# A change to a kernel

A Trainium2 kernel in raw Bass. Each change is traced through the code before it is run; then its result is given, and at the end why.

## The inputs

The reference program's inputs, by name, type and shape:

~~~text
r_dense_features: float32 [512, 128]
ids: int32 [512, 26]
tbl_0: float32 [125000, 128]
tbl_1: float32 [1250, 128]
tbl_2: float32 [1250, 128]
tbl_3: float32 [12500, 128]
tbl_4: float32 [1250, 128]
tbl_5: float32 [12500, 128]
tbl_6: float32 [12500, 128]
tbl_7: float32 [1000, 128]
tbl_8: float32 [1250, 128]
tbl_9: float32 [1250, 128]
tbl_10: float32 [12500, 128]
tbl_11: float32 [1250, 128]
tbl_12: float32 [12500, 128]
tbl_13: float32 [12500, 128]
tbl_14: float32 [1000, 128]
tbl_15: float32 [12500, 128]
tbl_16: float32 [1250, 128]
tbl_17: float32 [1000, 128]
tbl_18: float32 [1250, 128]
tbl_19: float32 [1000, 128]
tbl_20: float32 [1000, 128]
tbl_21: float32 [12500, 128]
tbl_22: float32 [1000, 128]
tbl_23: float32 [1000, 128]
tbl_24: float32 [1000, 128]
tbl_25: float32 [1000, 128]
W_top1: float32 [607, 512]
b_top1: float32 [512]
W_top2: float32 [512, 256]
b_top2: float32 [256]
W_top3: float32 [256, 1]
~~~

## The kernel

This version passes the check below.

~~~python
import concourse.bass as bass
from concourse import mybir
from contextlib import ExitStack
BATCH = 512
D = 128
P = 128
ROWS = [125000, 1250, 1250, 12500, 1250, 12500, 12500, 1000, 1250, 1250, 12500, 1250, 12500,
        12500, 1000, 12500, 1250, 1000, 1250, 1000, 1000, 12500, 1000, 1000, 1000, 1000]
NUM_SPARSE = len(ROWS)
F = NUM_SPARSE + 1
H1, H2 = 512, 256
NT = BATCH // P
ONE_HOT = [7, 14, 17, 19, 20, 22, 23, 24]
GATHERED = [i for i in range(NUM_SPARSE) if i not in ONE_HOT]
ORDER = [0] + [i + 1 for i in ONE_HOT + GATHERED]
G0 = 1 + len(ONE_HOT)
KR = 125
C = ROWS[ONE_HOT[0]] // KR
GROUPS = [GATHERED[i:i + 4] for i in range(0, len(GATHERED), 4)]
NG = len(GATHERED)
AFTER_QUARTER = [[[0, 1], [2], [3, 4], []], [[0], [1], [2], [3]]]
Q = 32
SLOTS = 6
FOLDED = F - 1 - P // Q * SLOTS
G1 = 1 + FOLDED
NQ = 4
QS = P // NQ
PAIR = 2 * P
PARTS = SLOTS + 1
TABLE_RING = 3
SPLIT_RING = 3
OH_RING = 6
W1_ORDER = [SLOTS] + list(range(SLOTS))
ACT_CHUNKS = [[C - 1] if k % 2 == 0 else [3, C - 1] for k in range(len(ONE_HOT))]
def made_by_act(k, c):
    return sum(map(len, ACT_CHUNKS[:k])) + len([i for i in ACT_CHUNKS[k] if i < c])
def made_by_dve(k, c):
    return C * k + c - made_by_act(k, c)
def pair_rows():
    row = D
    for a in range(F):
        for b in range(a + 1, F):
            f, g = sorted((ORDER.index(a), ORDER.index(b)))
            if g < G1:
                yield F + f, g - 1, row
            else:
                yield Q * ((g - G1) // SLOTS) + f, (g - G1) % SLOTS, row
            row += 1
def dlrm_tower(nc, dense_t, idx_dram, oh_ids, tables, w1_dram, wd_dram, b1_dram, w2_dram, b2_dram, w3_dram, out):
    fp32 = mybir.dt.float32
    f32r = mybir.dt.float32r
    i32 = mybir.dt.int32
    ALU = mybir.AluOpType
    ACT = mybir.ActivationFunctionType
    ctx = ExitStack()
    with ctx:
        def sb(name, shape, dt=fp32):
            return ctx.enter_context(nc.sbuf_tensor(name, shape, dt))
        def sem(name):
            return ctx.enter_context(nc.semaphore(name))
        idx = sb("idx", [P, NT, NUM_SPARSE], i32)
        rows = sb("rows", [P, 2, NG, D])
        space = sb("space", [P, PARTS * H1])
        table = space[:, 0:TABLE_RING * C * D].rearrange("p (r n) -> p r n", r=TABLE_RING)
        w1 = space[:, :].rearrange("p (c n) -> p c n", c=PARTS)
        table_hi = sb("table_hi", [P, SPLIT_RING, C * D], f32r)
        table_lo = sb("table_lo", [P, SPLIT_RING, C * D], f32r)
        ids_all = sb("ids_all", [P, TABLE_RING, BATCH], i32)
        square = sb("square", [P, BATCH])
        one = sb("one", [P, 1])
        one_hot = sb("one_hot", [P, OH_RING, BATCH], f32r)
        row_no_i = sb("row_no_i", [P, C], i32)
        row_no = sb("row_no", [P, C])
        minus_row_no = sb("minus_row_no", [P, C])
        ident = sb("ident", [P, P])
        e_t = sb("e_t", [D, BATCH, Q])
        dense = sb("dense", [D, BATCH])
        dense_hi = sb("dense_hi", [D, BATCH], f32r)
        dense_lo = sb("dense_lo", [D, BATCH], f32r)
        z = sb("z", [P, SLOTS, P])
        z_hi = sb("z_hi", [P, SLOTS, PAIR], f32r)
        z_lo = sb("z_lo", [P, SLOTS, PAIR], f32r)
        w1_hi = sb("w1_hi", [P, PARTS, H1], f32r)
        w1_lo = sb("w1_lo", [P, PARTS, H1], f32r)
        w2 = sb("w2", [P, H1 // P, H2])
        w3 = sb("w3", [P, H2 // P])
        b1 = sb("b1", [P, H1 // P])
        b2 = sb("b2", [P, H2 // P])
        h1 = sb("h1", [P, H1 // P, PAIR])
        h2 = square[:, :].rearrange("p (m b) -> p m b", m=H2 // P)
        y = sb("y", [1, BATCH])
        ps = ctx.enter_context(nc.psum_tensor("ps", [P, 8 * 512], fp32))
        bank = ps[:, :].rearrange("p (k n) -> p k n", k=8)
        gram = ps[:, :].rearrange("p (k t n) -> p k t n", k=4, n=P)
        l1_bank = [4, 5, 0, 1]
        idx_in = sem("idx_in")
        dense_in = sem("dense_in")
        ids_in = [sem(f"ids_in{i}") for i in range(TABLE_RING)]
        table_in = [[sem(f"table_in{i}_{h}") for h in range(2)] for i in range(TABLE_RING)]
        w_in = sem("w_in")
        wd_in = sem("wd_in")
        w1_in = sem("w1_in")
        rows_in = [[sem(f"rows_in{t}_{q}") for q in range(len(GROUPS))] for t in range(NT)]
        cleared = sem("cleared")
        ident_ready = sem("ident_ready")
        iota_ready = sem("iota_ready")
        row_no_ready = sem("row_no_ready")
        pad_ready = sem("pad_ready")
        z_cleared = sem("z_cleared")
        copies_ready = sem("copies_ready")
        folded_act = sem("folded_act")
        folded_dve = sem("folded_dve")
        dense_ready = sem("dense_ready")
        dense_hi_ready = sem("dense_hi_ready")
        dense_lo_ready = sem("dense_lo_ready")
        w1_summed = sem("w1_summed")
        w1_hi_ready = sem("w1_hi_ready")
        w1_lo_ready = sem("w1_lo_ready")
        hi_ready = sem("hi_ready")
        lo_ready = sem("lo_ready")
        squared = sem("squared")
        one_hot_dve = sem("one_hot_dve")
        one_hot_act = sem("one_hot_act")
        one_hot_used = sem("one_hot_used")
        transposed = sem("transposed")
        table_kept = sem("table_kept")
        kept_act = sem("kept_act")
        kept_dve = sem("kept_dve")
        gram_done = sem("gram_done")
        z_act = sem("z_act")
        z_dve = sem("z_dve")
        z_hi_ready = sem("z_hi_ready")
        z_lo_ready = sem("z_lo_ready")
        h1_done = sem("h1_done")
        h1_act = sem("h1_act")
        h1_dve = sem("h1_dve")
        h2_done = sem("h2_done")
        h2_act = sem("h2_act")
        h2_dve = sem("h2_dve")
        y_done = sem("y_done")
        y_kept = sem("y_kept")
        stored = sem("stored")
        def half_cols(h):
            return slice(h * C // 2 * D, (h + 1) * C // 2 * D)
        def wait_groups(eng, n):
            eng.wait_ge(kept_act, (n + 1) // 2)
            if n >= 2:
                eng.wait_ge(kept_dve, n // 2)
        def group_places(t, q):
            f = G0 + 4 * q
            return e_t[:, t * P:(t + 1) * P, f:f + len(GROUPS[q])].rearrange("p b f -> p f b")
        def group_bank(t, q):
            k = q if t == 0 else 6 + (t * len(GROUPS) + q) % 2
            return bank[:, k, 0:P * len(GROUPS[q])].rearrange("p (f b) -> p f b", b=P)
        def take_interactions(copy, eng, folded, t, q, quadrants):
            i = NQ * t + q
            two_banks = gram[:, i % (2 * NQ) % 3, :, :]
            def take(s, j, rows, g0, n):
                b0 = QS * q + s
                return copy(z[Q * j:Q * j + rows, 0:n, b0:b0 + QS - 3:4].rearrange("p c t -> p t c"),
                            two_banks[Q * s:Q * s + rows, :, F * s + g0:F * s + g0 + n])
            for s in quadrants:
                take(s, 0, Q, 1, FOLDED).then_inc(folded, 1)
            for s in quadrants:
                for j in range(1, 4):
                    take(s, j, Q, G1 + SLOTS * j, SLOTS)
            if i == 0:
                eng.wait_ge(z_cleared, 1)
            eng.wait_ge(folded, len(quadrants) * (i + 1))
            for s in quadrants:
                last = take(s, 0, F, G1, SLOTS)
            return last
        def z_cols(t, q):
            b0 = QS * q
            return slice(b0, b0 + QS), slice(t % 2 * P + b0, t % 2 * P + b0 + QS)
        block = ctx.enter_context(nc.Block())
        @block.sync
        def _(sp):
            sp.dma_start(idx[:], idx_dram).then_inc(idx_in, 16)
            for k, f in enumerate(ONE_HOT):
                slot = k % TABLE_RING
                src = tables[f].rearrange("(p c) d -> p (c d)", p=KR)
                if k >= TABLE_RING:
                    sp.wait_ge(one_hot_dve, made_by_dve(k - TABLE_RING + 1, 0))
                    sp.wait_ge(one_hot_act, made_by_act(k - TABLE_RING + 1, 0))
                sp.dma_start(ids_all[:, slot, :], oh_ids[k:k + 1, :].partition_broadcast(P)).then_inc(ids_in[slot], 16)
                if k >= TABLE_RING:
                    sp.wait_ge(hi_ready, 2 * (k - TABLE_RING + 1))
                    sp.wait_ge(lo_ready, 2 * (k - TABLE_RING + 1))
                for h in range(2):
                    cols = half_cols(h)
                    sp.dma_start(table[0:112, slot, cols], src[0:112, cols]).then_inc(table_in[slot][h], 16)
                    sp.dma_start(table[112:KR, slot, cols], src[112:KR, cols]).then_inc(table_in[slot][h], 16)
                if k == 0:
                    sp.dma_start(dense[:], dense_t).then_inc(dense_in, 16)
            sp.dma_start(w2[:], w2_dram).then_inc(w_in, 16)
            sp.dma_start(w3[:], w3_dram).then_inc(w_in, 16)
            sp.dma_start(b1[:], b1_dram).then_inc(w_in, 16)
            sp.dma_start(b2[:], b2_dram).then_inc(w_in, 16)
            sp.dma_start(w1[:, SLOTS, :], wd_dram[0]).then_inc(wd_in, 16)
            sp.dma_start(h1[:, 0:2, :].rearrange("p n b -> p (n b)"), wd_dram[1]).then_inc(wd_in, 16)
            sp.wait_ge(hi_ready, 2 * len(ONE_HOT))
            sp.wait_ge(lo_ready, 2 * len(ONE_HOT))
            sp.dma_start(w1[:, 0:SLOTS, :], w1_dram).then_inc(w1_in, 16)
            sp.wait_ge(y_kept, NT // 2)
            sp.dma_start(out, y[:]).then_inc(stored, 16)
            sp.wait_ge(stored, 16)
        @block.gpsimd
        def _(pool):
            nc.gpsimd.iota(row_no_i[:], pattern=[[1, C]], base=0, channel_multiplier=C).then_inc(iota_ready, 1)
            nc.gpsimd.memset(ident[:], 0.0).then_inc(cleared, 1)
            pool.wait_ge(cleared, 1)
            nc.gpsimd.affine_select(out=ident[:], in_=ident[:], compare_op=ALU.not_equal, fill=1.0, base=0,
                                    pattern=[[-1, P]], channel_multiplier=1).then_inc(ident_ready, 1)
            pool.wait_ge(idx_in, 16)
            for t in range(NT):
                for n, f in enumerate(GATHERED):
                    if t >= 2 and n % 4 == 0:
                        pool.wait_ge(transposed, (t - 2) * len(GROUPS) + n // 4 + 1)
                    nc.gpsimd.indirect_dma_start(
                        out=rows[:, t % 2, n, :], out_offset=None, in_=tables[f],
                        in_offset=bass.IndirectOffsetOnAxis(ap=idx[:, t, f:f + 1], axis=0),
                    ).then_inc(rows_in[t][n // 4], 16)
        @block.vector
        def _(dve):
            nc.vector.memset(e_t[:, :, F + FOLDED:Q], 0.0).then_inc(pad_ready, 1)
            nc.vector.memset(z[0:Q, FOLDED:SLOTS, :], 0.0).then_inc(z_cleared, 1)
            dve.wait_ge(iota_ready, 1)
            nc.vector.tensor_copy(row_no[:], row_no_i[:]).then_inc(row_no_ready, 1)
            nc.vector.tensor_scalar(minus_row_no[:], row_no_i[:], -1.0, None, ALU.mult).then_inc(row_no_ready, 1)
            nc.vector.memset(one[:], 1.0).then_inc(row_no_ready, 1)
            dve.wait_ge(row_no_ready, 3)
            def table_rest(k, h):
                cols = half_cols(h)
                dve.wait_ge(hi_ready, 2 * k + h + 1)
                if k >= SPLIT_RING:
                    dve.wait_ge(one_hot_used, C * (k - SPLIT_RING + 1))
                nc.vector.tensor_tensor(table_lo[0:KR, k % SPLIT_RING, cols], table[0:KR, k % TABLE_RING, cols],
                                        table_hi[0:KR, k % SPLIT_RING, cols].bitcast(fp32), ALU.subtract
                                        ).then_inc(lo_ready, 1)
            for k in range(len(ONE_HOT)):
                for c in range(C):
                    if k == 0 and c == 2:
                        table_rest(0, 0)
                    if c == 3:
                        table_rest(k, 1)
                    if c == C - 1 and k + 1 < len(ONE_HOT):
                        table_rest(k + 1, 0)
                    if c in ACT_CHUNKS[k]:
                        continue
                    if c == 0:
                        dve.wait_ge(ids_in[k % TABLE_RING], 16 * (k // TABLE_RING + 1))
                    n = C * k + c
                    if n >= OH_RING:
                        dve.wait_ge(one_hot_used, n - OH_RING + 1)
                    nc.vector.tensor_scalar(one_hot[0:KR, n % OH_RING, :], ids_all[0:KR, k % TABLE_RING, :],
                                            row_no[0:KR, c:c + 1], None, ALU.is_equal).then_inc(one_hot_dve, 1)
            def keep_groups(t, qs):
                for q in qs:
                    n = t * len(GROUPS) + q
                    if n % 2:
                        dve.wait_ge(transposed, n + 1)
                        nc.vector.tensor_copy(group_places(t, q), group_bank(t, q)).then_inc(kept_dve, 1)
            def z_rest(i):
                cols, pair_cols = z_cols(i // NQ, i % NQ)
                dve.wait_ge(z_hi_ready, i + 1)
                nc.vector.tensor_tensor(z_lo[:, :, pair_cols], z[:, :, cols], z_hi[:, :, pair_cols].bitcast(fp32),
                                        ALU.subtract).then_inc(z_lo_ready, 1)
            keep_groups(0, range(len(GROUPS)))
            dve.wait_ge(dense_hi_ready, 1)
            nc.vector.tensor_tensor(dense_lo[:], dense[:], dense_hi[:].bitcast(fp32), ALU.subtract
                                    ).then_inc(dense_lo_ready, 1)
            dve.wait_ge(wd_in, 32)
            nc.vector.tensor_tensor(w1[:, SLOTS, :], w1[:, SLOTS, :], h1[:, 0:2, :].rearrange("p n b -> p (n b)"),
                                    ALU.add).then_inc(w1_summed, 1)
            for t in range(NT):
                for q in range(NQ):
                    i = NQ * t + q
                    dve.wait_ge(gram_done, i + 1)
                    if i >= NQ:
                        dve.wait_ge(z_hi_ready, i - NQ + 1)
                        dve.wait_ge(z_lo_ready, i - NQ + 1)
                    take_interactions(nc.vector.tensor_copy, dve, folded_dve, t, q, (0, 1)).then_inc(z_dve, 1)
                    if t < NT - 1:
                        keep_groups(t + 1, AFTER_QUARTER[t % 2][q])
                    if q or t % 2:
                        z_rest(i - 1)
                    if q == NQ - 1 and t % 2:
                        z_rest(i)
                    if i < PARTS:
                        c = W1_ORDER[i]
                        dve.wait_ge(w1_hi_ready, i + 1)
                        nc.vector.tensor_tensor(w1_lo[:, c, :], w1[:, c, :], w1_hi[:, c, :].bitcast(fp32),
                                                ALU.subtract).then_inc(w1_lo_ready, 1)
                if t % 2 == 0:
                    continue
                u = t // 2
                if u == 0:
                    dve.wait_ge(w_in, 16 * 4)
                for n in (1, 3):
                    dve.wait_ge(h1_done, 4 * u + n + 1)
                    nc.vector.tensor_scalar(h1[:, n, :], bank[:, l1_bank[n], 0:PAIR], b1[:, n:n + 1], 0.0,
                                            ALU.add, ALU.max).then_inc(h1_dve, 1)
                if t < NT - 1:
                    keep_groups(t + 1, range(4, len(GROUPS)))
                dve.wait_ge(h2_done, 2 * u + 2)
                nc.vector.tensor_scalar(h2[:, 1, :], bank[:, 3, 0:PAIR], b2[:, 1:2], 0.0, ALU.add, ALU.max
                                        ).then_inc(h2_dve, 1)
        @block.scalar
        def _(act):
            def keep_table(k):
                act.wait_ge(one_hot_used, C * (k + 1))
                nc.scalar.copy(e_t[:, :, 1 + k], bank[:, 6 + k % 2, :]).then_inc(table_kept, 1)
            def round_table(k, h):
                cols = half_cols(h)
                act.wait_ge(table_in[k % TABLE_RING][h], 32 * (k // TABLE_RING + 1))
                if k >= SPLIT_RING:
                    act.wait_ge(one_hot_used, C * (k - SPLIT_RING + 1))
                nc.scalar.copy(table_hi[0:KR, k % SPLIT_RING, cols], table[0:KR, k % TABLE_RING, cols]
                               ).then_inc(hi_ready, 1)
            def make_one_hot(k, c, half):
                made = made_by_act(k, c)
                if c == ACT_CHUNKS[k][0]:
                    act.wait_ge(ids_in[k % TABLE_RING], 16 * (k // TABLE_RING + 1))
                if made:
                    act.wait_ge(one_hot_act, made)
                nc.scalar.activation(square[0:KR, :], ids_all[0:KR, k % TABLE_RING, :], ACT.Square,
                                     bias=minus_row_no[0:KR, c:c + 1]).then_inc(squared, 1)
                if k + 1 < len(ONE_HOT):
                    for h in half:
                        round_table(k + 1, h)
                n = C * k + c
                if n >= OH_RING:
                    act.wait_ge(one_hot_used, n - OH_RING + 1)
                act.wait_ge(squared, made + 1)
                nc.scalar.activation(one_hot[0:KR, n % OH_RING, :], square[0:KR, :], ACT.Relu,
                                     bias=one[0:KR, :], scale=-2.0).then_inc(one_hot_act, 1)
            round_table(0, 0)
            round_table(0, 1)
            act.wait_ge(row_no_ready, 3)
            for k in range(len(ONE_HOT)):
                halves = [[0, 1]] if len(ACT_CHUNKS[k]) == 1 else [[0], [1]]
                for c, half in zip(ACT_CHUNKS[k], halves):
                    make_one_hot(k, c, half)
                if k >= 1:
                    keep_table(k - 1)
                if k == 2:
                    act.wait_ge(dense_in, 16)
                    nc.scalar.copy(e_t[:, :, 0], dense[:]).then_inc(dense_ready, 1)
                    nc.scalar.copy(e_t[:, :, F], dense[:]).then_inc(copies_ready, 1)
                if k == 4:
                    nc.scalar.copy(dense_hi[:], dense[:]).then_inc(dense_hi_ready, 1)
                    act.wait_ge(table_kept, 1)
                    nc.scalar.copy(e_t[:, :, F + 1], e_t[:, :, 1]).then_inc(copies_ready, 1)
            keep_table(len(ONE_HOT) - 1)
            def keep_groups(t, qs):
                for q in qs:
                    n = t * len(GROUPS) + q
                    if n % 2 == 0:
                        act.wait_ge(transposed, n + 1)
                        nc.scalar.copy(group_places(t, q), group_bank(t, q)).then_inc(kept_act, 1)
            keep_groups(0, range(len(GROUPS)))
            def round_weights(i):
                if i == 0:
                    act.wait_ge(w1_summed, 1)
                if i == 1:
                    act.wait_ge(w1_in, 16)
                c = W1_ORDER[i]
                nc.scalar.copy(w1_hi[:, c, :], w1[:, c, :]).then_inc(w1_hi_ready, 1)
            round_weights(0)
            for t in range(NT):
                for q in range(NQ):
                    i = NQ * t + q
                    act.wait_ge(gram_done, i + 1)
                    if i >= NQ:
                        act.wait_ge(z_hi_ready, i - NQ + 1)
                        act.wait_ge(z_lo_ready, i - NQ + 1)
                    take_interactions(nc.scalar.copy, act, folded_act, t, q, (2, 3)).then_inc(z_act, 1)
                    if t < NT - 1:
                        keep_groups(t + 1, AFTER_QUARTER[t % 2][q])
                    if i + 1 < PARTS:
                        round_weights(i + 1)
                    cols, pair_cols = z_cols(t, q)
                    act.wait_ge(z_act, i + 1)
                    act.wait_ge(z_dve, i + 1)
                    nc.scalar.copy(z_hi[:, :, pair_cols], z[:, :, cols]).then_inc(z_hi_ready, 1)
                if t % 2 == 0:
                    continue
                u = t // 2
                if u == 0:
                    act.wait_ge(w_in, 16 * 4)
                for n in (0, 2):
                    act.wait_ge(h1_done, 4 * u + n + 1)
                    nc.scalar.activation(h1[:, n, :], bank[:, l1_bank[n], 0:PAIR], ACT.Relu, bias=b1[:, n:n + 1]
                                         ).then_inc(h1_act, 1)
                if t < NT - 1:
                    keep_groups(t + 1, range(4, len(GROUPS)))
                act.wait_ge(h2_done, 2 * u + 1)
                nc.scalar.activation(h2[:, 0, :], bank[:, 2, 0:PAIR], ACT.Relu, bias=b2[:, 0:1]).then_inc(h2_act, 1)
                act.wait_ge(y_done, u + 1)
                nc.scalar.copy(y[:, u * PAIR:(u + 1) * PAIR], bank[0:1, 2, PAIR:2 * PAIR]).then_inc(y_kept, 1)
        @block.tensor
        def _(pe):
            def transpose_groups(t, qs):
                for q in qs:
                    n = t * len(GROUPS) + q
                    pe.wait_ge(rows_in[t][q], 16 * len(GROUPS[q]))
                    if t == 1 and q < 2:
                        pe.wait_ge(table_kept, len(ONE_HOT))
                    elif t:
                        wait_groups(pe, n - 1)
                    for i in range(len(GROUPS[q])):
                        last = nc.tensor.transpose(group_bank(t, q)[:, i, :], rows[:, t % 2, 4 * q + i, :], ident[:])
                    last.then_inc(transposed, 1)
            pe.wait_ge(ident_ready, 1)
            n = 0
            for k in range(len(ONE_HOT)):
                if k >= 2:
                    pe.wait_ge(table_kept, k - 1)
                for c in range(C):
                    if c in (0, C // 2):
                        pe.wait_ge(hi_ready, 2 * k + int(c > 0) + 1)
                        pe.wait_ge(lo_ready, 2 * k + int(c > 0) + 1)
                    if c in ACT_CHUNKS[k]:
                        pe.wait_ge(one_hot_act, made_by_act(k, c) + 1)
                    else:
                        pe.wait_ge(one_hot_dve, made_by_dve(k, c) + 1)
                    rows_c = slice(c * D, (c + 1) * D)
                    nc.tensor.matmul(bank[:, 6 + k % 2, :], table_hi[0:KR, k % SPLIT_RING, rows_c],
                                     one_hot[0:KR, n % OH_RING, :], start=c == 0, stop=False)
                    nc.tensor.matmul(bank[:, 6 + k % 2, :], table_lo[0:KR, k % SPLIT_RING, rows_c],
                                     one_hot[0:KR, n % OH_RING, :], start=False, stop=c == C - 1
                                     ).then_inc(one_hot_used, 1)
                    n += 1
                q = k - len(ONE_HOT) + len(GROUPS)
                if q >= 0:
                    transpose_groups(0, [q])
            for t in range(NT):
                u = t // 2
                wait_groups(pe, (t + 1) * len(GROUPS))
                if t == 0:
                    pe.wait_ge(pad_ready, 1)
                    pe.wait_ge(dense_ready, 1)
                    pe.wait_ge(copies_ready, FOLDED)
                for q in range(NQ):
                    i = t % 2 * NQ + q
                    if i >= 3:
                        pe.wait_ge(z_act, NQ * t + q - 2)
                        pe.wait_ge(z_dve, NQ * t + q - 2)
                    elif i == 1 and u:
                        pe.wait_ge(y_kept, u)
                    for g in range(QS // 4):
                        b0 = t * P + q * QS + 4 * g
                        last = nc.tensor.matmul(gram[:, i % 3, g, 0:4 * F],
                                                e_t[:, b0:b0 + 4, :].rearrange("p s f -> p (s f)"),
                                                e_t[:, b0:b0 + 4, 0:F], start=True, stop=True)
                    last.then_inc(gram_done, 1)
                    if t < NT - 1:
                        transpose_groups(t + 1, AFTER_QUARTER[t % 2][q])
                if t % 2 == 0:
                    continue
                cols = slice(u * PAIR, (u + 1) * PAIR)
                def layer1(n, weights, part, x, start=False, stop=False):
                    return nc.tensor.matmul(bank[:, l1_bank[n], 0:PAIR], weights[:, part, n * P:(n + 1) * P], x,
                                            start=start, stop=stop)
                if u == 0:
                    pe.wait_ge(dense_lo_ready, 1)
                    pe.wait_ge(w1_hi_ready, 1)
                    pe.wait_ge(w1_lo_ready, 1)
                pe.wait_ge(z_act, NQ * t + 3)
                pe.wait_ge(z_dve, NQ * t + 3)
                for n in range(H1 // P):
                    layer1(n, w1_hi, SLOTS, dense_hi[:, cols], start=True)
                    layer1(n, w1_hi, SLOTS, dense_lo[:, cols])
                    layer1(n, w1_lo, SLOTS, dense_hi[:, cols])
                if u == 0:
                    pe.wait_ge(w1_hi_ready, PARTS)
                    pe.wait_ge(w1_lo_ready, PARTS)
                pe.wait_ge(z_hi_ready, NQ * (t + 1))
                for n in range(H1 // P):
                    for c in range(SLOTS):
                        layer1(n, w1_hi, c, z_hi[:, c, :])
                        layer1(n, w1_lo, c, z_hi[:, c, :])
                    if n == 0:
                        pe.wait_ge(z_lo_ready, NQ * (t + 1))
                    for c in range(SLOTS):
                        last = layer1(n, w1_hi, c, z_lo[:, c, :], stop=c == SLOTS - 1)
                    last.then_inc(h1_done, 1)
                if t < NT - 1:
                    transpose_groups(t + 1, range(4, len(GROUPS)))
                for m in range(H2 // P):
                    for n in range(H1 // P):
                        if m == 0:
                            if n % 2 == 0:
                                pe.wait_ge(h1_act, 2 * u + n // 2 + 1)
                            else:
                                pe.wait_ge(h1_dve, 2 * u + n // 2 + 1)
                        last = nc.tensor.matmul(bank[:, 2 + m, 0:PAIR], w2[:, n, m * P:(m + 1) * P], h1[:, n, :],
                                                start=n == 0, stop=n == H1 // P - 1)
                    last.then_inc(h2_done, 1)
                y_row = bank[0:1, 2, PAIR:2 * PAIR]
                pe.wait_ge(h2_act, u + 1)
                nc.tensor.matmul(y_row, w3[:, 0:1], h2[:, 0, :], start=True, stop=False)
                pe.wait_ge(h2_dve, u + 1)
                nc.tensor.matmul(y_row, w3[:, 1:2], h2[:, 1, :], start=False, stop=True).then_inc(y_done, 1)
def kernel(**inputs):
    import numpy as np
    import concourse.bacc as bacc
    from concourse.bass_utils import run_bass_kernel_spmd
    ids = np.asarray(inputs["ids"])
    w1 = np.asarray(inputs["W_top1"])
    pairs = D + F * (F - 1) // 2
    w1_laid = np.zeros((P, SLOTS, H1), w1.dtype)
    for p, c, row in pair_rows():
        w1_laid[p, c] = w1[row]
    laid_out = {
        "dense_t": np.asarray(inputs["r_dense_features"]).T,
        "idx": ids.reshape(NT, P, NUM_SPARSE).transpose(1, 0, 2),
        "oh_ids": ids.T[ONE_HOT],
        "w1": w1_laid,
        "wd": np.stack([w1[0:D], w1[pairs:pairs + D]]),
        "b1": np.asarray(inputs["b_top1"]).reshape(H1 // P, P).T,
        "w2": np.asarray(inputs["W_top2"]).reshape(H1 // P, P, H2).transpose(1, 0, 2),
        "b2": np.asarray(inputs["b_top2"]).reshape(H2 // P, P).T,
        "w3": np.asarray(inputs["W_top3"]).reshape(H2 // P, P).T,
    }
    laid_out.update({f"tbl_{i}": inputs[f"tbl_{i}"] for i in range(NUM_SPARSE)})
    nc = bacc.Bacc("TRN2", target_bir_lowering=False, num_devices=1)
    arrays, dram = {}, {}
    for name, a in laid_out.items():
        a = np.ascontiguousarray(a)
        arrays[f"in_{name}"] = a
        dram[name] = nc.dram_tensor(f"in_{name}", a.shape, mybir.dt.from_np(a.dtype), kind="ExternalInput").ap()
    out = nc.dram_tensor("out_y", (1, BATCH), mybir.dt.float32, kind="ExternalOutput").ap()
    dlrm_tower(nc, dram["dense_t"], dram["idx"], dram["oh_ids"], [dram[f"tbl_{i}"] for i in range(NUM_SPARSE)],
               dram["w1"], dram["wd"], dram["b1"], dram["w2"], dram["b2"], dram["w3"], out)
    result = run_bass_kernel_spmd(nc, [arrays], core_ids=[0])
    return result.results[0]["out_y"].reshape(BATCH, 1)
~~~

## The check

Each version is built for the chip and then run in the instruction-level simulator with its race detector on. The run must end, and the outputs must be finite and agree with the reference within bounds. A version can fail by a data race, a semaphore race, a deadlock, NaN or inf, wrong values, a read of memory that it has not written, or a refusal by the build. The simulator fills memory that was never written with NaN and refuses most reads of bytes that still belong to an earlier tile.

## Change 1, to the kernel above

~~~diff
--- before.py
+++ after.py
@@ -30,7 +30,9 @@
 TABLE_RING = 3
 SPLIT_RING = 3
 OH_RING = 6
-W1_ORDER = [SLOTS] + list(range(SLOTS))
+EARLY = list(range(len(ONE_HOT) % TABLE_RING * C * D // H1, (len(ONE_HOT) % TABLE_RING + 1) * C * D // H1))
+LATE = [c for c in range(SLOTS) if c not in EARLY]
+W1_ORDER = [SLOTS] + EARLY + LATE
 ACT_CHUNKS = [[C - 1] if k % 2 == 0 else [3, C - 1] for k in range(len(ONE_HOT))]
 def made_by_act(k, c):
     return sum(map(len, ACT_CHUNKS[:k])) + len([i for i in ACT_CHUNKS[k] if i < c])
@@ -99,7 +101,8 @@
         table_in = [[sem(f"table_in{i}_{h}") for h in range(2)] for i in range(TABLE_RING)]
         w_in = sem("w_in")
         wd_in = sem("wd_in")
-        w1_in = sem("w1_in")
+        w1_early = sem("w1_early")
+        w1_late = sem("w1_late")
         rows_in = [[sem(f"rows_in{t}_{q}") for q in range(len(GROUPS))] for t in range(NT)]
         cleared = sem("cleared")
         ident_ready = sem("ident_ready")
@@ -199,9 +202,12 @@
             sp.dma_start(b2[:], b2_dram).then_inc(w_in, 16)
             sp.dma_start(w1[:, SLOTS, :], wd_dram[0]).then_inc(wd_in, 16)
             sp.dma_start(h1[:, 0:2, :].rearrange("p n b -> p (n b)"), wd_dram[1]).then_inc(wd_in, 16)
+            sp.wait_ge(hi_ready, 2 * (len(ONE_HOT) - 2))
+            sp.wait_ge(lo_ready, 2 * (len(ONE_HOT) - 2))
+            sp.dma_start(w1[:, EARLY[0]:EARLY[-1] + 1, :], w1_dram[:, EARLY[0]:EARLY[-1] + 1, :]).then_inc(w1_early, 16)
             sp.wait_ge(hi_ready, 2 * len(ONE_HOT))
             sp.wait_ge(lo_ready, 2 * len(ONE_HOT))
-            sp.dma_start(w1[:, 0:SLOTS, :], w1_dram).then_inc(w1_in, 16)
+            sp.dma_start(w1[:, LATE[0]:LATE[-1] + 1, :], w1_dram[:, LATE[0]:LATE[-1] + 1, :]).then_inc(w1_late, 16)
             sp.wait_ge(y_kept, NT // 2)
             sp.dma_start(out, y[:]).then_inc(stored, 16)
             sp.wait_ge(stored, 16)
@@ -273,6 +279,13 @@
             dve.wait_ge(wd_in, 32)
             nc.vector.tensor_tensor(w1[:, SLOTS, :], w1[:, SLOTS, :], h1[:, 0:2, :].rearrange("p n b -> p (n b)"),
                                     ALU.add).then_inc(w1_summed, 1)
+            def weights_rest(i):
+                c = W1_ORDER[i]
+                dve.wait_ge(w1_hi_ready, i + 1)
+                nc.vector.tensor_tensor(w1_lo[:, c, :], w1[:, c, :], w1_hi[:, c, :].bitcast(fp32),
+                                        ALU.subtract).then_inc(w1_lo_ready, 1)
+            for i in range(1 + len(EARLY)):
+                weights_rest(i)
             for t in range(NT):
                 for q in range(NQ):
                     i = NQ * t + q
@@ -287,11 +300,8 @@
                         z_rest(i - 1)
                     if q == NQ - 1 and t % 2:
                         z_rest(i)
-                    if i < PARTS:
-                        c = W1_ORDER[i]
-                        dve.wait_ge(w1_hi_ready, i + 1)
-                        nc.vector.tensor_tensor(w1_lo[:, c, :], w1[:, c, :], w1_hi[:, c, :].bitcast(fp32),
-                                                ALU.subtract).then_inc(w1_lo_ready, 1)
+                    if 1 <= i < PARTS - len(EARLY):
+                        weights_rest(i + len(EARLY))
                 if t % 2 == 0:
                     continue
                 u = t // 2
@@ -352,7 +362,6 @@
                     nc.scalar.copy(dense_hi[:], dense[:]).then_inc(dense_hi_ready, 1)
                     act.wait_ge(table_kept, 1)
                     nc.scalar.copy(e_t[:, :, F + 1], e_t[:, :, 1]).then_inc(copies_ready, 1)
-            keep_table(len(ONE_HOT) - 1)
             def keep_groups(t, qs):
                 for q in qs:
                     n = t * len(GROUPS) + q
@@ -360,14 +369,18 @@
                         act.wait_ge(transposed, n + 1)
                         nc.scalar.copy(group_places(t, q), group_bank(t, q)).then_inc(kept_act, 1)
             keep_groups(0, range(len(GROUPS)))
+            keep_table(len(ONE_HOT) - 1)
             def round_weights(i):
                 if i == 0:
                     act.wait_ge(w1_summed, 1)
                 if i == 1:
-                    act.wait_ge(w1_in, 16)
+                    act.wait_ge(w1_early, 16)
+                if i == 1 + len(EARLY):
+                    act.wait_ge(w1_late, 16)
                 c = W1_ORDER[i]
                 nc.scalar.copy(w1_hi[:, c, :], w1[:, c, :]).then_inc(w1_hi_ready, 1)
-            round_weights(0)
+            for i in range(1 + len(EARLY)):
+                round_weights(i)
             for t in range(NT):
                 for q in range(NQ):
                     i = NQ * t + q
@@ -378,8 +391,8 @@
                     take_interactions(nc.scalar.copy, act, folded_act, t, q, (2, 3)).then_inc(z_act, 1)
                     if t < NT - 1:
                         keep_groups(t + 1, AFTER_QUARTER[t % 2][q])
-                    if i + 1 < PARTS:
-                        round_weights(i + 1)
+                    if i + 1 + len(EARLY) < PARTS:
+                        round_weights(i + 1 + len(EARLY))
                     cols, pair_cols = z_cols(t, q)
                     act.wait_ge(z_act, i + 1)
                     act.wait_ge(z_dve, i + 1)
@@ -415,6 +428,9 @@
             pe.wait_ge(ident_ready, 1)
             n = 0
             for k in range(len(ONE_HOT)):
+                q = k - len(ONE_HOT) + len(GROUPS)
+                if q >= 0:
+                    transpose_groups(0, [q])
                 if k >= 2:
                     pe.wait_ge(table_kept, k - 1)
                 for c in range(C):
@@ -432,9 +448,6 @@
                                      one_hot[0:KR, n % OH_RING, :], start=False, stop=c == C - 1
                                      ).then_inc(one_hot_used, 1)
                     n += 1
-                q = k - len(ONE_HOT) + len(GROUPS)
-                if q >= 0:
-                    transpose_groups(0, [q])
             for t in range(NT):
                 u = t // 2
                 wait_groups(pe, (t + 1) * len(GROUPS))
@@ -467,9 +480,10 @@
                     pe.wait_ge(dense_lo_ready, 1)
                     pe.wait_ge(w1_hi_ready, 1)
                     pe.wait_ge(w1_lo_ready, 1)
-                pe.wait_ge(z_act, NQ * t + 3)
-                pe.wait_ge(z_dve, NQ * t + 3)
                 for n in range(H1 // P):
+                    if n % 2 == 0:
+                        pe.wait_ge(z_act, NQ * t + 2 + n // 2)
+                        pe.wait_ge(z_dve, NQ * t + 2 + n // 2)
                     layer1(n, w1_hi, SLOTS, dense_hi[:, cols], start=True)
                     layer1(n, w1_hi, SLOTS, dense_lo[:, cols])
                     layer1(n, w1_lo, SLOTS, dense_hi[:, cols])
~~~

### Trace

1. Hunks in diff order.
- Constants: `EARLY`, `LATE`, and a new `W1_ORDER`. They decide which parts of `space` are loaded early and which late, and the order in which they are rounded.
- Semaphores: `w1_in` becomes `w1_early` and `w1_late`.
- SP: an early DMA into `w1[:, EARLY]` behind `hi_ready`/`lo_ready` counts of 2 * 6, then a late DMA.
- DVE: `weights_rest(i)` runs for the first parts before the tile loop; the in-loop condition is shifted.
- ACT: `keep_table(len(ONE_HOT) - 1)` moves from before `keep_groups(0, ...)` to after it. `round_weights` has two waits and an early run; its in-loop index shifts.
- PE: `transpose_groups(0, [q])` moves from the end of table k's iteration to its start.
- PE: the layer 1 wait on `z_act`/`z_dve` is split between n = 0 and n = 2.

2. Constants. `ONE_HOT` has 8 tables and C = 1000 / 125 = 8. One table slot is C * D = 1024 columns, which is two parts of 512. `8 % 3 * 8 * 128 // 512` = 4 and `3 * 8 * 128 // 512` = 6, so `EARLY` = [4, 5], `LATE` = [0, 1, 2, 3] and `W1_ORDER` = [6, 4, 5, 0, 1, 2, 3]. `LATE` is contiguous, so the slice `LATE[0]:LATE[-1] + 1` is 0:4. The shapes agree on both sides of both DMAs.

3. Does the early DMA overwrite a table still in use? Parts 4 and 5 are columns 2048 to 3071, slot 2, used by tables 2 and 5 only (8 would be next and does not exist). The readers are `round_table` and `table_rest`. ACT increments `hi_ready` in the order 2k + h, and DVE increments `lo_ready` in the same order: (0,0), (0,1), (1,0), and so on. A count of 12 on each covers tables 0 to 5, both halves. The SP waits close it. The late DMA covers slots 0 and 1 (tables 6 and 7) behind counts of 16, so it is ordered too.

4. Do the weight counts meet? ACT before the loop runs `round_weights` 0, 1, 2: 0 waits `w1_summed`, 1 waits `w1_early`. In the loop, `i + 1 + 2 < 7` gives i = 0..3 and `round_weights` 3..6, where 3 (`1 + len(EARLY)`) waits `w1_late`. DVE runs 0, 1, 2 before the loop and `1 <= i < 5` gives 3..6 at i = 1..4. At i = 1 it needs `w1_hi_ready` 4, produced by ACT at i = 0. PE's wait for `PARTS` = 7 is reached after the t = 1 grams; DVE's last one falls at i = 4, the first quarter of t = 1. `w1_summed` comes from DVE before its `weights_rest(0)`. No cycle appears here.

5. Layer 1 wait. `l1_bank` is [4, 5, 0, 1]. At t = 1 the n = 0 wait is 4 + 2 = 6 takes, so takes 0..5 are done; take 5 reads pair 5 % 3 = 2, banks 4 and 5. The n = 2 wait is 7; take 6 reads pair 0, banks 0 and 1. At t = 3 the counts are 14 and 15: take 13 has 13 % 8 = 5, pair 2, and take 14 has 6, pair 0. Banks 4 and 5 are free before n = 0 and 1 write them, and banks 0 and 1 before n = 2 and 3 do.

6. Moved transposes. q = k - 8 + 5 = k - 3, so k = 3..7 give q = 0..4. They write banks 0..4, while the table products are in banks 6 and 7, so no bank is shared. Their inputs come from gathers of t = 0, which wait only for `idx_in`. `rows_in[0][q]` is met without help from PE, so no deadlock is added. After k = 7 begins, `transposed` reaches 5 before table 7's matmuls.

7. Moved `keep_table(7)`. It waits `one_hot_used` 64, then writes `e_t[:, :, 8]` from bank 7 and increments `table_kept` to 8. Before it, ACT now runs `keep_groups(0, ...)` for n = 0, 2, 4, which need `transposed` 1, 3, 5. PE posts those before the table 7 matmuls, so these copies may finish while table 7 is still being summed. `kept_act` then reaches 3 before `keep_table(7)` starts. No deadlock: ACT already made table 7's one-hots and ran `keep_table(6)` in its k loop.

8. Who orders `e_t[:, :, 8]` before the first Gram product? PE after its k loop runs `wait_groups(pe, 5)`: `kept_act` 3 and `kept_dve` 2. Then `pad_ready` 1, `dense_ready` 1 and `copies_ready` 2. The copies are increments in ACT's k = 2 and k = 4 iterations. DVE's `keep_groups` covers n = 1 and 3, which need only `transposed` 2 and 4; none of DVE's earlier instructions waits on `table_kept`. The wait `pe.wait_ge(table_kept, k - 1)` at k = 7 asks for 6.

9. The explicit wait `pe.wait_ge(table_kept, len(ONE_HOT))` stands in `transpose_groups` for t = 1 and q < 2. It is called with `AFTER_QUARTER[0][0]` = [0, 1], after the sixteen... corrected: QS // 4 = 32 // 4 = 8 matmuls of quarter 0 have been issued. So it comes too late for quarter 0; it protects quarters 1 to 3 only.

10. Does quarter 0 read that column? The matmul takes `e_t[:, b0:b0 + 4, :]` as stationary and `e_t[:, b0:b0 + 4, 0:F]` as moving, with b0 = 0, 4, ..., 28. Column 8 is in both. `keep_table(7)` writes it for all 512 samples, including those 32. ACT's program order used to put that write ahead of `kept_act`; now it lies behind it, and the count of 3 says nothing about it. The Trainium skill's overview page states that engines run in parallel and synchronise only through semaphores.

11. Concrete timing. PE's last table 7 matmul raises `one_hot_used` to 64, which starts ACT's copy of 512 columns. PE's other waits can already be met, so PE goes straight on to read column 8 as ACT writes it. Column 8 has no earlier writer (`pad_ready` clears only 29 to 31), so unwritten NaN bytes could be read as well. Both are one missing order.

12. Forecast: the weight DMAs, layer 1 waits and transposes hold. The fault expected first is a data race between ACT's write of `e_t[:, :, 8]` and PE's quarter 0 Gram reads, unordered on every schedule. NaN from the same bytes is the second candidate, as it depends on timing and on what is checked first.

Verdict before the run: it fails with a data race (chance of passing: 4 in 100).

### Result

The version read memory that it had not written, or went out of bounds.

~~~text
RuntimeError: Attempt to read data for sbuf tensor e_t (id: 19) accessed memory that's partially uninitialized
~~~

## Trying a fix

Steps 8 to 11 found it: the partially uninitialized `e_t` is likely column 8, written by `keep_table(7)`, whose count no PE wait before quarter 0 covers. The repair can supply `table_kept` 8 there; waiting in PE keeps the moved copy where the change put it.

~~~diff
--- before.py
+++ after.py
@@ -455,4 +455,5 @@
                     pe.wait_ge(pad_ready, 1)
                     pe.wait_ge(dense_ready, 1)
+                    pe.wait_ge(table_kept, len(ONE_HOT))
                     pe.wait_ge(copies_ready, FOLDED)
                 for q in range(NQ):
~~~

ACT alone raises `table_kept`, in table order, so 8 means that columns 1 to 8 are written before any Gram product reads them. `keep_table(7)` needs only `one_hot_used` 64 and `transposed` 5, both posted by PE before this wait, so no cycle arises. The early weight DMA and the split layer 1 waits recount as ordered. The remaining risk is a second fault that the stopped run never reached. Chance of passing: 94 in 100.

The patched version passed the check.

The run confirms that waiting for `table_kept` 8 before quarter 0 lets the check pass; the patched version was not run on a chip. The patch cures the fault and keeps every part of the change. It gives up only the overlap of the column 8 copy with quarter 0, which was never safe. The later `table_kept` wait in `transpose_groups` now adds no order, and may stay.

## Why change 1 failed

The deciding rule comes from the code and the Trainium skill's overview page: engines are ordered only by semaphores, so a count covers a copy only if it is raised by that copy or by one ordered after it. In the passing kernel the column 8 copy preceded `keep_groups` on ACT, whose queue the skill's PSUM page calls strict FIFO, so `kept_act` 3 implied it. A chip is harmed too: PE could multiply stale bytes (not run).

The trace in hindsight. Steps 7 to 10 reach the cause. Step 12 goes wrong in ranking "a data race between ACT's write of `e_t[:, :, 8]` and PE's quarter 0 Gram reads" first, with unwritten bytes second and only as NaN. Step 11 had already set down that column 8 "has no earlier writer". The check lists a read of unwritten memory as its own failure, and the run stopped at such a read, so it needed weighing against the data race.

Step 11 says that PE's other waits "can already be met" when `one_hot_used` reaches 64. That is one possible schedule, and there is another. ACT still runs `keep_table(6)` and three group copies after its last one-hot, so PE may be held by `kept_act` 3. That does not help: after the third group copy posts 3, PE can be released with ACT's column 8 copy still unfinished, and nothing makes PE wait for its completion. Both orders were readable from the ACT and PE blocks. Step 1 gives `round_weights` two waits; with the one on `w1_summed` it has three. The patched version supplies that wait.

To carry over. When a copy is moved behind others on its queue, check each wait that covered it only through a later count of that queue. If its bytes have no earlier writer, weigh an uninitialized read as a failure of its own beside a race report.
